# A change to a kernel

A Trainium2 kernel in raw Bass. Each change is traced through the code before it is run; then its result is given, and at the end why.

## The inputs

From the reference program:

~~~python
kernel_name = 'mk_flamingo_gated_d1_seqx_r4_95759a'
_drawn_inputs = setup_inputs
def setup_inputs(seed: int=0):
    np.random.seed(seed)
    _w = jnp.asarray
    def _rec_inputs():
        import jax
        import jax.numpy as jnp
        _rk = jax.random.key(seed)
        x = 7.22e-05 + 1 * jax.random.normal(jax.random.fold_in(_rk, 1), (16, 128, 512), jnp.float32)
        _lenS = 128 - jax.random.randint(jax.random.fold_in(_rk, 7), (16,), 0, max(1, 128 // 4) + 1, jnp.int32)
        _lenS2 = 128 - jax.random.randint(jax.random.fold_in(_rk, 8), (16,), 0, max(1, 128 // 4) + 1, jnp.int32)
        _ctx_2048P = jax.random.normal(jax.random.fold_in(_rk, 11), (16, 16, 512), jnp.float32)
        _ctx_2048c = jax.random.dirichlet(jax.random.fold_in(_rk, 511), 0.3 * jnp.ones((16,), jnp.float32), (16, 128))
        _ctx_2048t = jnp.einsum('bsk,bkd->bsd', _ctx_2048c, _ctx_2048P)
        _ctx_2048t = _ctx_2048t * jax.lax.rsqrt(jnp.mean(jnp.square(_ctx_2048t)) + 1e-12) * 0.953939
        ctx_2048 = 4.13588e-05 + 0.999923 * (_ctx_2048t + 0.3 * jax.random.normal(jax.random.fold_in(_rk, 611), (16, 128, 512), jnp.float32))
        _g = jax.random.normal(jax.random.fold_in(_rk, 9001), (2, 1), jnp.float32)
        _g = jnp.sign(_g) * jnp.maximum(jnp.abs(_g), 1.0) + (_g == 0) * 1.0
        g_xattn = _g[0]
        g_ffn = _g[1]
        return (x, ctx_2048, g_xattn, g_ffn)
    x, ctx_2048, g_xattn, g_ffn = _rec_inputs()
    def _L0_xattn_setup():
        import jax, jax.numpy as jnp
        import numpy as np
        N_HEAD = 8
        key = jax.random.key(seed)
        k1, k2, k3 = jax.random.split(key, 3)
        b, d, m = (4, 256, 512)
        c, n = (256, 512)
        q = jax.random.normal(k1, (b, d, m), dtype=jnp.float32)
        k = jax.random.normal(k2, (d // d * b, d, n), dtype=jnp.float32).reshape(b, d, n)
        v = jax.random.normal(k3, (b, c, n), dtype=jnp.float32)
        return {'q': q, 'k': k, 'v': v}
    _L0_xattn_all = _L0_xattn_setup()
    _L0_xattn_in = {k: v for k, v in _L0_xattn_all.items() if k in ()}
    del _L0_xattn_all
    def _L0_ffn_setup():
        import jax, jax.numpy as jnp
        import numpy as np
        B, S, H, E = (4, 512, 512, 8)
        key = jax.random.key(seed)
        k_x, k_wg, k_w, k_b = jax.random.split(key, 4)
        x = jax.random.normal(k_x, (B, S, H), dtype=jnp.float32)
        wg = jax.random.normal(k_wg, (H, E), dtype=jnp.float32) * (1.0 / np.sqrt(H))
        W = jax.random.normal(k_w, (E, H, H), dtype=jnp.float32) * (1.0 / np.sqrt(H))
        b = jax.random.normal(k_b, (E, H), dtype=jnp.float32) * 0.01
        return {'x': x, 'wg': wg, 'W': W, 'b': b}
    _L0_ffn_all = _L0_ffn_setup()
    _L0_ffn_in = {k: v for k, v in _L0_ffn_all.items() if k in ('wg', 'W', 'b')}
    del _L0_ffn_all
    return {'x': x, 'ctx_2048': ctx_2048, 'g_xattn': g_xattn, 'g_ffn': g_ffn, 'L0_ffn_wg': _L0_ffn_in['wg'], 'L0_ffn_W': _L0_ffn_in['W'], 'L0_ffn_b': _L0_ffn_in['b']}
def setup_inputs(seed=0):
    import zlib
    import numpy as np
    out = dict(_drawn_inputs(seed))
    spreads = {}
    factors = {'L0_ffn_b': 8.0}
    for name, (base, spread) in spreads.items():
        noise = np.random.default_rng([zlib.crc32(name.encode()), seed]).standard_normal(out[name].shape)
        drawn = base * np.exp(spread * noise) if base else spread * noise
        out[name] = jnp.asarray(drawn.astype(out[name].dtype))
    for name, factor in factors.items():
        out[name] = (out[name] * factor).astype(out[name].dtype)
    return out
~~~

## The kernel

This version passes the check below. Parts that the changes do not touch are left out, as marked.

~~~python
import concourse.bass as bass
from concourse import mybir
from contextlib import ExitStack
F32, BF16, I32, U32 = mybir.dt.float32, mybir.dt.bfloat16, mybir.dt.int32, mybir.dt.uint32
ALU = mybir.AluOpType
ACT = mybir.ActivationFunctionType
AX = mybir.AxisListType
NB, ROWS, DM = 16, 128, 512
NH, DH = 8, 16
NG, NJ = 2, 4
NC = DM // 128
STEPS = NG * NC
# ... lines 13 to 15 left out
KA = 128
EPS = 1e-5
NE = 8
NT = NB * ROWS
CAP = NT
NSLOT = NT // 128 + NE - 1
NONE = 2 * NT
# ... lines 23 to 34 stand in the diff
    def __init__(self, eng, sem):
        self.eng, self.sem, self.base, self.n = eng, sem, 0, 0
    def add(self, op):
        op.then_inc(self.sem, 1)
        self.n += 1
    def settle(self):
        self.eng.wait_ge(self.sem, self.base + self.n)
def wait(eng, sem, value):
    if not isinstance(value, int) or value > 0:
        eng.wait_ge(sem, value)
# ... lines 45 to 64 stand in the diff
        def sb(name, shape, dt=F32):
            return ctx.enter_context(nc.sbuf_tensor(name, shape, dt))
        def sem(name):
            return ctx.enter_context(nc.semaphore(name))
        parts_dram = nc.dram_tensor("parts_dram", [NB, 2, NP, ROWS, DM], BF16, kind="Internal").ap()
        recs_dram = nc.dram_tensor("recs_dram", [NT, REC], F32, kind="Internal").ap()
        table_dram = nc.dram_tensor("table_dram", [NE * CAP, 1], I32, kind="Internal").ap()
        table_blocks = table_dram.rearrange("(k p) o -> k (p o)", p=128)
        identity = sb("identity", [128, 128])
        earlier = sb("earlier", [128, 128], BF16)
# ... lines 75 to 77 left out
        gates = sb("gates", [128, 4])
# ... lines 79 to 82 left out
        expert_iota = sb("expert_iota", [128, NE])
        block_iota = sb("block_iota", [128, NE, NB])
# ... lines 85 to 91 stand in the diff
        xp_in = sb("xp_in", [128, DM])
        k_in = sb("k_in", [128, DM])
        v_in = sb("v_in", [128, NC, NG, NJ, DH])
        x_in = sb("x_in", [128, DM])
# ... lines 96 to 98 left out
        q_stack = sb("q_stack", [128, 2, NG, NJ, DM], BF16)
# ... lines 100 to 105 stand in the diff
        low_num = sb("low_num", [128, DM])
        high_num = sb("high_num", [128, DM])
        num = sb("num", [128, DM])
        den = sb("den", [128, DM])
# ... lines 110 to 116 stand in the diff
        rs1 = sb("rs1", [128, 3])
        st2 = sb("st2", [128, 6])
        mv2 = sb("mv2", [128, 2])
        rs2 = sb("rs2", [128, 3])
        logits = sb("logits", [128, NE])
# ... lines 122 to 127 left out
        gate_inv = sb("gate_inv", [128, 1])
        onehot = sb("onehot", [128, NE], BF16)
        place = sb("place", [128, NE])
# ... lines 131 to 134 left out
        count = sb("count", [128, NE])
# ... lines 136 to 149 left out
        slot_f = sb("slot_f", [128, 4])
        slot_block = sb("slot_block", [128, 1], I32)
        slot_expert = sb("slot_expert", [1, 128], I32)
        slot_tokens = sb("slot_tokens", [32, 128], I32)
        slot_tokens_f = sb("slot_tokens_f", [32, 128])
        token_cols = sb("token_cols", [128, 32], I32)
        ps_scores = ctx.enter_context(nc.psum_tensor("ps_scores", [128, 2, 2, DM], F32))
        ps_ring = ctx.enter_context(nc.psum_tensor("ps_ring", [128, 2, DM], F32))
        ps_pv = ctx.enter_context(nc.psum_tensor("ps_pv", [128, NG, DM], F32))
# ... lines 159 to 165 left out
        w_loaded = sem("w_loaded")
# ... lines 167 to 173 stand in the diff
        gates_ready = sem("gates_ready")
        ln1_stats, ln1_rstd, qn_ready = sem("ln1_stats"), sem("ln1_rstd"), sem("qn_ready")
        high_cast, mid_cast = sem("high_cast"), sem("mid_cast")
# ... lines 177 to 188 stand in the diff
        onehot_ready, dest_ready, gate_ready = sem("onehot_ready"), sem("dest_ready"), sem("gate_ready")
        dve_chain, pool_chain = sem("dve_chain"), sem("pool_chain")
        bias_in = sem("bias_in")
        slots_ready, expert_ready = sem("slots_ready"), sem("expert_ready")
        tokens_in, tokens_f, cols_ready = sem("tokens_in"), sem("tokens_f"), sem("cols_ready")
# ... lines 194 to 196 left out
        y_stored = [sem(f"y_stored{r}") for r in range(NREC)]
# ... lines 198 to 207 stand in the diff
            start = after_first() if after_first else None
# ... lines 209 to 221 left out
        def _(sp):
# ... lines 223 to 255 left out
            def load_shift(B, g):
                sp.wait_ge(shift_ready, B.b * 2 + (g + 1))
                for t in range(NP):
                    sp.dma_start(q_stack[KS + t:KS + t + 1, B.p, g].rearrange("o j (c m) -> o (j c) m", c=NC),
                                 shift_parts[:, g, t]).then_inc(shift_in[g], 16)
            def load_weights(B):
                n = NC * NE * DM // NB
                sp.dma_start(w_sb[:].rearrange("p c e n -> p (c e n)")[:, bass.ds(B.b * n, n)],
                             w_t[bass.ds(B.b, 1)].rearrange("o p n -> (o p) n")).then_inc(w_loaded, 16)
# ... lines 265 to 271 stand in the diff
            sp.dma_start(wg_sb[:].rearrange("p c e -> p (c e)"), wg_t).then_inc(consts_in, 16)
            load_values(Batch(0, 0))
            load_rows_keys(Batch(0, 1))
            sp.wait_ge(dve_const, DVE_CONSTS)
            for g in range(NG):
                load_stack(Batch(0, 0), g)
# ... lines 278 to 293 stand in the diff
                    load_stack(B.plus(2), 0)
                if not isinstance(B.b, int) or B.b + 4 < NB:
                    load_rows_keys(B.plus(4))
                if nxt:
                    load_shift(B.plus(1), 0)
# ... lines 299 to 306 stand in the diff
            sp.dma_start(bias_sb.rearrange("p e n -> p (e n)"), bias.partition_broadcast(128)).then_inc(bias_in, 16)
            store_record(Batch(7, 1))
        @block.gpsimd
        def _(pool):
            chain = Chain(pool, pool_chain)
            steps = [lambda: nc.gpsimd.memset(identity[:], 0.0),
                     lambda: nc.gpsimd.affine_select(out=identity[:], in_=identity[:], compare_op=ALU.not_equal, fill=1.0,
                                                     base=0, pattern=[[-1, 128]], channel_multiplier=1),
                     lambda: nc.gpsimd.memset(earlier[:], 1.0),
                     lambda: nc.gpsimd.affine_select(out=earlier[:], in_=earlier[:], compare_op=ALU.is_gt, fill=0.0,
                                                     base=0, pattern=[[1, 128]], channel_multiplier=-1),
# ... lines 318 to 362 left out
            def lows(B):
                for s in range(2):
                    pool.wait_ge(mid_cast, B.b * 2 + (s + 1))
                    nc.gpsimd.tensor_tensor(parts[:, s, 2], resid[:, s], parts[:, s, 1], ALU.subtract).then_inc(low_ready, 1)
# ... lines 367 to 369 left out
            def add_attention(B):
                pool.wait_ge(high_read, B.b + 1)
                chain.add(nc.gpsimd.tensor_tensor(num[:], low_num[:], high_num[:], ALU.add))
# ... lines 373 to 385 stand in the diff
                                        ALU.subtract).then_inc(shift_ready, 1)
            def store_tokens(B):
                pool.wait_ge(dest_ready, B.b + 1)
                stand_alone(pool)
                if isinstance(B.b, int) and B.b == 0:
                    pool.wait_ge(table_set, 16)
                pool.indirect_dma_start(table_dram, bass.IndirectOffsetOnAxis(ap=dest_i[:, 0:1], axis=0),
                                        token_i[:], None).then_inc(table_out, 16)
            for n in range(3):
# ... lines 395 to 398 left out
                if n == 0:
# ... lines 400 to 425 stand in the diff
            add_attention(last)
            rstd2(last)
            store_tokens(last)
            pool.wait_ge(slots_ready, 1)
            pool.wait_ge(table_out, 16 * NB)
# ... lines 431 to 437 stand in the diff
                                        bass.IndirectOffsetOnAxis(ap=token_cols[:, s:s + 1], axis=0),
# ... lines 439 to 453 left out
        def _(act):
            act.wait_ge(consts_in, 16 * 3)
            nc.scalar.activation(gates[:, 2:4], gates[:, 0:2], ACT.Tanh).then_inc(gates_ready, 1)
            def norm1(B):
                act.wait_ge(ln1_rstd, B.b + 1)
                wait(act, rest_ready, B.b * 2)
# ... lines 460 to 470 stand in the diff
                    wait(act, parts_out, B.b * 16)
                    nc.scalar.copy(parts[:, s, 0], src[:]).then_inc(high_cast, 1)
            def cast_mid(B):
                for s in range(2):
                    act.wait_ge(rest_ready, B.b * 2 + (s + 1))
                    nc.scalar.copy(parts[:, s, 1], resid[:, s]).then_inc(mid_cast, 1)
# ... lines 477 to 483 left out
            def sum_gate(B):
                act.wait_ge(top_ready, B.b + 1)
                nc.scalar.activation(gate_exp[:], logits[:], ACT.Exp, bias=neg_top[:],
                                     accum_out=gate_sum[:]).then_inc(gate_summed, 1)
# ... lines 488 to 499 left out
            def emit(B, prev, prev2, nxt, prep):
                for k in range(STEPS):
                    exps(B, k)
                    if k == 1 and prev:
# ... lines 504 to 526 stand in the diff
                wait(act, y_full, s - 1)
                nc.scalar.copy(xt[:, r % 2].rearrange("p c n -> p (c n)"), ps_xt[:, r % 2]).then_inc(f_xt_ready, 1)
# ... lines 529 to 533 left out
        def _(dve):
            chain = Chain(dve, dve_chain)
            steps = [lambda: nc.vector.memset(v_ones[:].rearrange("p a c g j d -> p (a c g j d)"), 1.0),
# ... lines 537 to 539 left out
                     lambda: nc.vector.memset(zeros[:], 0.0),
# ... lines 541 to 547 stand in the diff
                      lambda: nc.vector.tensor_scalar(low_gate[:], low_half[:], gates[:, 2:3], None, ALU.mult),
                      lambda: nc.vector.tensor_scalar(high_gate[:], high_half[:], gates[:, 2:3], None, ALU.mult),
# ... lines 550 to 556 left out
            for e in range(NE):
# ... lines 558 to 577 stand in the diff
            def mean1(B):
                chain.settle()
                stand_alone(dve)
                nc.vector.bn_aggr(mv1[:], st1[:]).then_inc(ln1_stats, 1)
            def turn_sums(B, g):
                if g == 0:
                    dve.wait_ge(low_read, B.b + 1)
                else:
                    dve.wait_ge(pv_done, B.b * STEPS + STEPS)
                nc.vector.transpose(den_turned[:, g], ps_pv[:, g]).then_inc((low_turned, high_turned)[g], 1)
            def invert_sums(B, g):
                dve.wait_ge((low_turned, high_turned)[g], B.b + 1)
                at = DH if g == 0 else 0
                chain.add(nc.vector.reciprocal(recip[:, g], den_turned[:, g].rearrange("p (t c) -> p t c", c=32)[:, :, at]))
            def spread_sums(g):
                chain.settle()
                to = 0 if g == 0 else DH
                chain.add(nc.vector.tensor_copy(recip_turned[:].rearrange("p (t c) -> p t c", c=32)[:, :, to:to + DH],
                                                recip[:, g].unsqueeze(2).to_broadcast([128, DM // 32, DH])))
            def turn_back(B):
                chain.settle()
                wait(dve, x1_done, B.b)
# ... lines 600 to 615 stand in the diff
                chain.settle()
                nc.vector.tensor_scalar(neg_top[:], top[:, 0:1], -1.0, None, ALU.mult).then_inc(top_ready, 1)
                chain.add(nc.vector.max_index(top_at[:], top[:], logits[:]))
            def expert_number(B):
                chain.settle()
                chain.add(nc.vector.tensor_copy(top_f[:], top_at[:, 0:1]))
# ... lines 622 to 632 stand in the diff
                chain.add(nc.vector.tensor_tensor(place[:], place[:], onehot[:], ALU.mult))
            def sum_places(B):
                chain.settle()
                chain.add(nc.vector.reduce_sum(dest_f[:], place[:], AX.X))
            def number_tokens(B):
                chain.settle()
                wait(dve, table_out, B.b * 16)
                chain.add(nc.vector.tensor_copy(dest_i[:], dest_f[:]))
                chain.add(nc.vector.tensor_copy(token_i[:], token_f[:]))
            def next_tokens(B):
                chain.settle()
                nc.vector.tensor_scalar(token_f[:], token_f[:], float(ROWS), None, ALU.add).then_inc(dest_ready, 1)
            def invert_gate(B):
                dve.wait_ge(gate_summed, B.b + 1)
# ... lines 647 to 653 stand in the diff
                mean1(Batch(0, n))
# ... lines 655 to 755 stand in the diff
                                                block_iota[:], ALU.is_gt),
# ... lines 757 to 768 left out
            ):
# ... lines 770 to 781 stand in the diff
                e = nc.vector.value_load(slot_expert[0:1, bass.ds(s, 1)],
                                         min_val=0, max_val=NE - 1)
                dve.wait_ge(y_full, s + 1)
                nc.vector.tensor_tensor(y_sum[r % 2], ps_y[:, r % 2],
                                        bias_sb[:, bass.ds(e, 1)].rearrange("p o n -> p (o n)"), ALU.add).then_inc(y_read, 1)
# ... lines 787 to 795 left out
            for s in range(NSLOT // NREC * NREC, NSLOT):
# ... lines 797 to 817 stand in the diff
                g, c = divmod(k, NC)
                if c == 0 and jp == 0:
                    pe.wait_ge(shift_in[g], B.b * 48 + 48)
                wait(pe, exp_done, B.b * (2 * STEPS) + (2 * k + jp - 1))
                for j in (2 * jp, 2 * jp + 1):
                    last = nc.tensor.matmul(ps_scores[:, jp, j % 2], k_stack[0:KA, B.p, g, j, c * 128:(c + 1) * 128],
                                            q_stack[0:KA, B.p, g, j], start=True, stop=True)
                last.then_inc(scores_ready, 1)
            def values(B, k):
                g, c = divmod(k, NC)
                pe.wait_ge(exp_done, B.b * (2 * STEPS) + (2 * k + 2))
                if k == 0:
# ... lines 830 to 911 stand in the diff
                pe.wait_ge(rec_in[r], i * 16 + 16)
                wait(pe, f_xt_ready, s - 1)
                for c in range(NC):
                    last = nc.tensor.transpose(ps_xt[:, r % 2, c * 128:(c + 1) * 128], recs_in[r][:, c * 128:(c + 1) * 128],
                                               identity[:])
                last.then_inc(f_xt_full, 1)
# ... lines 918 to 968 left out
~~~

## The check

Each version is built for the chip and then run in the instruction-level simulator with its race detector on. The run must end, and the outputs must be finite and agree with the reference within bounds. A version can fail by a data race, a semaphore race, a deadlock, NaN or inf, wrong values, a read of memory that it has not written, or a refusal by the build. The simulator fills memory that was never written with NaN and refuses most reads of bytes that still belong to an earlier tile.

## Change 1, to the kernel above

~~~diff
--- before.py
+++ after.py
@@ -23,12 +23,14 @@
 REC = 2 * DM + 4
 NREC = 4
 QTERM = [0, 0, 0, 1, 1, 2]
-RING_FIRST, RING_BATCH = 34, 37
-DVE_BATCH, POOL_BATCH = 17, 11
+RING_FIRST, RING_BATCH = 33, 34
+DVE_BATCH, POOL_BATCH = 15, 15
 class Batch:
     def __init__(self, i, p):
         self.i, self.p = i + p // 2, p % 2
         self.b = self.i * 2 + self.p
+    def known(self, b):
+        return isinstance(self.b, int) and self.b == b
     def plus(self, n):
         return Batch(self.i, self.p + n) if n >= 0 else Batch(self.i - 1, self.p + n + 2)
 class Chain:
@@ -45,20 +47,16 @@
 def stand_alone(eng):
     eng.nop(nofuse=True)
 class Turns:
-    def __init__(self, B, ahead, rows):
-        if isinstance(B.b, int) and B.b == 0:
-            self.full0 = self.read0 = self.odd = RING_FIRST
-        else:
-            self.full0 = B.b * RING_BATCH + (2 * RING_FIRST - RING_BATCH)
-            self.read0 = B.b * (RING_BATCH - 1) + (2 * RING_FIRST - RING_BATCH + 1)
-            self.odd = B.p * RING_BATCH + RING_BATCH
-        self.rows_at = (6 * NC + 1 if ahead else 0) if rows else None
+    def __init__(self, base):
+        self.base = base
+    def at(self, n):
+        return self.base + n
     def slot(self, n):
-        return (self.odd + n) % 2
-    def fulls(self, n):
-        return self.full0 + n
-    def reads(self, n):
-        return self.read0 + (n - (self.rows_at is not None and n > self.rows_at))
+        return (RING_FIRST + n) % 2
+    def free(self, n):
+        return self.base + (n - 1)
+def ring_of(B):
+    return Turns(B.b * RING_BATCH + RING_FIRST)
 def build(nc, x_rows, x_perm, k_perm, v_t, w_t, wg_t, bias, g_attn, g_ffn, out):
     ctx = ExitStack()
     with ctx:
@@ -85,7 +83,6 @@
         up_to = sb("up_to", [128, NE, NE])
         slot_iota = sb("slot_iota", [128, 1])
         zeros = sb("zeros", [NP, NJ * DM], BF16)
-        mark = sb("mark", [1, 1])
         none_i = sb("none_i", [128, 128], I32)
         wg_sb = sb("wg_sb", [128, NC, NE])
         w_sb = sb("w_sb", [128, NC, NE, DM])
@@ -100,6 +97,7 @@
         k_stack = sb("k_stack", [128, 2, NG, NJ, DM], BF16)
         v_ones = sb("v_ones", [128, 2, NC, NG, NJ, 2 * DH])
         neg_max = sb("neg_max", [128, NG, NJ, NC])
+        shift = sb("shift", [NJ * NC, NG, 128])
         shift_rest = sb("shift_rest", [NJ * NC, NG, 128])
         shift_parts = sb("shift_parts", [NJ * NC, NG, NP, 128], BF16)
         probs = sb("probs", [128, 2, NJ, DM])
@@ -110,7 +108,7 @@
         den_turned = sb("den_turned", [128, NG, DM])
         recip = sb("recip", [128, NG, DM // 32])
         recip_turned = sb("recip_turned", [128, DM])
-        rec = sb("rec", [128, REC])
+        rec = sb("rec", [128, 2, REC])
         xt = sb("xt", [128, 2, NC, 128])
         st1 = sb("st1", [128, 6])
         mv1 = sb("mv1", [128, 2])
@@ -167,7 +165,7 @@
         parts_out = sem("parts_out")
         stack_in = [[sem(f"stack_in{p}{g}") for g in range(NG)] for p in range(2)]
         shift_in = [sem(f"shift_in{g}") for g in range(NG)]
-        rec_out = sem("rec_out")
+        rec_out = [sem(f"rec_out{p}") for p in range(2)]
         table_out = sem("table_out")
         pool_const = sem("pool_const")
         dve_const = sem("dve_const")
@@ -177,12 +175,14 @@
         rest_ready, low_ready = sem("rest_ready"), sem("low_ready")
         v_ready = sem("v_ready")
         ring_full, ring_free = sem("ring_full"), sem("ring_free")
-        rows_taken = sem("rows_taken")
+        rows_full, rows_taken = sem("rows_full"), sem("rows_taken")
+        logits_full, logits_taken = sem("logits_full"), sem("logits_taken")
+        ranks_full, ranks_taken = sem("ranks_full"), sem("ranks_taken")
+        experts_full, tokens_full = sem("experts_full"), sem("tokens_full")
         shift_ready = sem("shift_ready")
         scores_ready, exp_done, pv_done = sem("scores_ready"), sem("exp_done"), sem("pv_done")
         low_read, high_read = sem("low_read"), sem("high_read")
         low_turned, high_turned = sem("low_turned"), sem("high_turned")
-        shift_rest_ready = sem("shift_rest_ready")
         recip_ready, x1_done = sem("recip_ready"), sem("x1_done")
         ln2_stats, ln2_rstd, xn2_ready = sem("ln2_stats"), sem("ln2_rstd"), sem("xn2_ready")
         top_ready, gate_summed = sem("top_ready"), sem("gate_summed")
@@ -198,10 +198,8 @@
         DVE_CONSTS = 18
         POOL_CONSTS = 13
         block = ctx.enter_context(nc.Block())
-        start_turns, end_turns = Turns(Batch(0, 0), True, False), Turns(Batch(7, 1), False, True)
-        start_turns.full0 = start_turns.read0 = start_turns.odd = 0
-        end_turns.full0, end_turns.read0 = end_turns.fulls(3), end_turns.reads(3)
-        end_turns.odd += 3
+        start_turns = Turns(0)
+        rows_bank, ranks_bank = ps_pv[:, 0], ps_pv[:, 1]
         def rounds(eng, emit, after_first=None):
             for n in range(2):
                 emit(Batch(n // 2, n % 2), n > 0, False, True, True)
@@ -265,7 +263,7 @@
             def store_record(B):
                 sp.wait_ge(gate_ready, B.b + 1)
                 stand_alone(sp)
-                sp.dma_start(recs_dram[bass.ds(B.b * ROWS, ROWS)], rec[:]).then_inc(rec_out, 16)
+                sp.dma_start(recs_dram[bass.ds(B.b * ROWS, ROWS)], rec[:, B.p]).then_inc(rec_out[B.p], 16)
             load_rows_keys(Batch(0, 0))
             sp.dma_start(gates[:, 0:1], g_attn.partition_broadcast(128)).then_inc(consts_in, 16)
             sp.dma_start(gates[:, 1:2], g_ffn.partition_broadcast(128)).then_inc(consts_in, 16)
@@ -278,16 +276,16 @@
             load_rows_keys(Batch(1, 0))
             for g in range(NG):
                 load_stack(Batch(0, 1), g)
-            for g in range(NG):
-                load_shift(Batch(0, 0), g)
+            load_shift(Batch(0, 0), 0)
             sp.wait_ge(pool_const, POOL_CONSTS)
             sp.dma_start(table_dram.rearrange("(k p) o -> k (p o)", p=128), none_i[:]).then_inc(table_set, 16)
             load_values(Batch(0, 1))
             load_rows_keys(Batch(1, 1))
             def emit(B, prev, prev2, nxt, prep):
+                load_weights(B)
+                load_shift(B, 1)
                 if prev2:
                     store_record(B.plus(-2))
-                load_weights(B)
                 stack = not isinstance(B.b, int) or B.b + 2 < NB
                 load_residual(B)
                 if stack:
@@ -299,8 +297,6 @@
                 if stack:
                     load_stack(B.plus(2), 1)
                     load_values(B.plus(2))
-                if nxt:
-                    load_shift(B.plus(1), 1)
             rounds(sp, emit)
             store_record(Batch(7, 0))
             sp.wait_ge(scores_ready, 2 * STEPS * NB)
@@ -373,13 +369,24 @@
                 chain.settle()
                 pool.wait_ge(recip_ready, B.b + 1)
                 pool.wait_ge(x_loaded, B.b * 16 + 16)
-                wait(pool, rec_out, B.b * 16)
+                wait(pool, rec_out[B.p], B.i * 16)
+                if not isinstance(B.b, int):
+                    stand_alone(pool)
                 chain.add(nc.gpsimd.tensor_tensor(num[:], num[:], den[:], ALU.mult))
                 chain.settle()
-                nc.gpsimd.tensor_tensor(rec[:, DM:2 * DM], num[:], x_in[:], ALU.add).then_inc(x1_done, 1)
-            def split_rest(B, g):
-                pool.wait_ge(shift_rest_ready, B.b * 2 + (g + 1))
+                nc.gpsimd.tensor_tensor(rec[:, B.p, DM:2 * DM], num[:], x_in[:], ALU.add).then_inc(x1_done, 1)
+            def split_maxima(B, g):
+                if g == 1:
+                    pool.wait_ge(ring_free, ring_of(B).at(1 if B.known(NB - 1) else 2))
+                else:
+                    pool.wait_ge(ring_free, start_turns.at(18) if B.known(0) else ring_of(B.plus(-1)).at(19))
                 stand_alone(pool)
+                chain.add(nc.gpsimd.tensor_copy(shift_parts[:, g, 0], shift[:, g]))
+                chain.settle()
+                chain.add(nc.gpsimd.tensor_tensor(shift_rest[:, g], shift[:, g], shift_parts[:, g, 0], ALU.subtract))
+                chain.settle()
+                if not isinstance(B.b, int):
+                    stand_alone(pool)
                 chain.add(nc.gpsimd.tensor_copy(shift_parts[:, g, 1], shift_rest[:, g]))
                 chain.settle()
                 nc.gpsimd.tensor_tensor(shift_parts[:, g, 2], shift_rest[:, g], shift_parts[:, g, 1],
@@ -400,26 +407,25 @@
                     pool.wait_ge(dve_const, DVE_CONSTS)
                     copy_values(B)
                 if n == 1:
-                    split_rest(Batch(0, 0), 0)
+                    split_maxima(Batch(0, 0), 0)
             def emit(B, prev, prev2, nxt, prep):
                 if prep:
                     rstd1(B.plus(3))
-                if prev2:
-                    store_tokens(B.plus(-2))
+                split_maxima(B, 1)
                 if prev:
                     add_attention(B.plus(-1))
                 if prep:
                     rests(B.plus(3))
                 if prev:
                     rstd2(B.plus(-1))
+                if prev2:
+                    store_tokens(B.plus(-2))
                 if nxt:
-                    split_rest(B.plus(1), 0)
+                    split_maxima(B.plus(1), 0)
                 if prep:
                     lows(B.plus(3))
                 if nxt:
                     copy_values(B.plus(1))
-                    split_rest(B.plus(1), 1)
-            split_rest(Batch(0, 0), 1)
             rounds(pool, emit, lambda: (chain, chain.n, POOL_BATCH))
             last = Batch(7, 1)
             store_tokens(last.plus(-1))
@@ -431,7 +437,8 @@
             pool.indirect_dma_start(slot_tokens[:], None, table_blocks,
                                     bass.IndirectOffsetOnAxis(ap=slot_block[0:32, 0:1], axis=0),
                                     bounds_check=NE * CAP // 128 - 1, oob_is_err=False).then_inc(tokens_in, 16)
-            pool.wait_ge(rec_out, 16 * NB)
+            for p in range(2):
+                pool.wait_ge(rec_out[p], 16 * NB // 2)
             pool.wait_ge(cols_ready, 1)
             def gather(s, r):
                 pool.indirect_dma_start(recs_in[r], None, recs_dram,
@@ -460,11 +467,11 @@
                 nc.scalar.activation(qn[:], xp_in[:], ACT.Identity, bias=rs1[:, 2:3], scale=rs1[:, 1:2]).then_inc(qn_ready, 1)
             def norm2(B):
                 act.wait_ge(ln2_rstd, B.b + 1)
-                nc.scalar.activation(rec[:, 0:DM], rec[:, DM:2 * DM], ACT.Identity, bias=rs2[:, 2:3],
+                nc.scalar.activation(rec[:, B.p, 0:DM], rec[:, B.p, DM:2 * DM], ACT.Identity, bias=rs2[:, 2:3],
                                      scale=rs2[:, 1:2]).then_inc(xn2_ready, 1)
-            def take_rows(B, u, n):
-                act.wait_ge(ring_full, u.fulls(n + 1))
-                nc.scalar.copy(xt[:, 0].rearrange("p c n -> p (c n)"), ps_ring[:, u.slot(n)]).then_inc(rows_taken, 1)
+            def take_rows(B):
+                act.wait_ge(rows_full, B.b + 1)
+                nc.scalar.copy(xt[:, 0].rearrange("p c n -> p (c n)"), rows_bank).then_inc(rows_taken, 1)
             def cast_high(B):
                 for s, (src, ready, value) in enumerate(((qn, qn_ready, B.b + 1), (k_in, xk_in, B.b * 32 + 32))):
                     act.wait_ge(ready, value)
@@ -504,23 +511,23 @@
                         read_high(B.plus(-1))
                     if k == 1 and prep:
                         norm1(B.plus(3))
+                    if k == 1 and prev2:
+                        sum_gate(B.plus(-2))
                     if k == 2 and prep:
                         cast_high(B.plus(3))
-                    if k == 4 and prev:
+                    if k == 3 and prev:
                         norm2(B.plus(-1))
-                    if k == 5 and prev:
-                        u = Turns(B, nxt, prev)
-                        take_rows(B.plus(-1), u, u.rows_at)
+                    if k == 4 and prep:
+                        cast_mid(B.plus(3))
                     if k == 5:
                         read_low(B)
-                    if k == 4 and prep:
-                        cast_mid(B.plus(3))
-                    if k == 7 and prev:
-                        sum_gate(B.plus(-1))
+                    if k == 6 and prev:
+                        take_rows(B.plus(-1))
             rounds(act, emit)
+            sum_gate(Batch(7, 0))
             read_high(Batch(7, 1))
             norm2(Batch(7, 1))
-            take_rows(Batch(7, 1), end_turns, 0)
+            take_rows(Batch(7, 1))
             sum_gate(Batch(7, 1))
             def evacuate(s, r):
                 act.wait_ge(f_xt_full, s + 1)
@@ -541,7 +548,7 @@
                      lambda: nc.vector.memset(low_half[:], 0.0)]
             steps += [lambda j=j: nc.vector.memset(low_half[32 * j:32 * j + DH], 1.0) for j in range(NJ)]
             steps += [lambda: nc.vector.tensor_scalar(high_half[:], low_half[:], -1.0, 1.0, ALU.mult, ALU.add),
-                      lambda: nc.vector.memset(rec[:, 2 * DM:REC], 0.0),
+                      lambda: nc.vector.memset(rec[:, :, 2 * DM:REC], 0.0),
                       lambda: nc.vector.memset(rec_buf[:], 0.0),
                       lambda: nc.vector.memset(slot_tokens_f[:], float(NONE)),
                       lambda: nc.vector.tensor_copy(slot_tokens[:], slot_tokens_f[:]),
@@ -558,20 +565,15 @@
                 chain.add(nc.vector.memset(up_to[:, e, 0:e + 1], 1.0))
             chain.settle()
             dve.wait_ge(pool_const, POOL_CONSTS)
-            def maximum(B, u, n, k, c):
+            def maximum(u, n, k, c):
                 g, j = divmod(k, NJ)
-                dve.wait_ge(ring_full, u.fulls(n + 1))
+                dve.wait_ge(ring_full, u.at(n + 1))
                 nc.vector.tensor_reduce(neg_max[:, g, j, c:c + 1], ps_ring[:, u.slot(n)], AX.X, ALU.max,
                                         negate=True).then_inc(ring_free, 1)
-            def split_maxima(B, u, n, g):
-                src = ps_ring[0:NJ * NC, u.slot(n), 0:128]
-                dve.wait_ge(ring_full, u.fulls(n + 1))
+            def take_maxima(B, u, n, g):
+                dve.wait_ge(ring_full, u.at(n + 1))
                 wait(dve, shift_in[g], B.b * 48)
-                chain.add(nc.vector.tensor_copy(shift_parts[:, g, 0], src))
-                chain.settle()
-                nc.vector.tensor_tensor(shift_rest[:, g], src, shift_parts[:, g, 0], ALU.subtract).then_inc(ring_free, 1)
-                dve.wait_ge(ring_free, u.reads(n + 1))
-                nc.vector.memset(mark[:], 0.0).then_inc(shift_rest_ready, 1)
+                nc.vector.tensor_copy(shift[:, g], ps_ring[0:NJ * NC, u.slot(n), 0:128]).then_inc(ring_free, 1)
             def stats1(B):
                 dve.wait_ge(xk_in, B.b * 32 + 32)
                 chain.add(nc.vector.bn_stats(st1[:], xp_in[:]))
@@ -600,16 +602,16 @@
                 nc.vector.transpose(den[:], recip_turned[:]).then_inc(recip_ready, 1)
             def stats2(B):
                 dve.wait_ge(x1_done, B.b + 1)
-                chain.add(nc.vector.bn_stats(st2[:], rec[:, DM:2 * DM]))
+                chain.add(nc.vector.bn_stats(st2[:], rec[:, B.p, DM:2 * DM]))
             def mean2(B):
                 chain.settle()
                 stand_alone(dve)
                 nc.vector.bn_aggr(mv2[:], st2[:]).then_inc(ln2_stats, 1)
-            def take_logits(B, u, n):
-                dve.wait_ge(ring_full, u.fulls(n + 1))
-                nc.vector.tensor_copy(logits[:], ps_ring[:, u.slot(n), 0:NE]).then_inc(ring_free, 1)
-            def find_top(B, u, n):
-                dve.wait_ge(ring_free, u.reads(n + 1))
+            def take_logits(B):
+                dve.wait_ge(logits_full, B.b + 1)
+                nc.vector.tensor_copy(logits[:], rows_bank[:, 0:NE]).then_inc(logits_taken, 1)
+            def find_top(B):
+                dve.wait_ge(logits_taken, B.b + 1)
                 stand_alone(dve)
                 chain.add(nc.vector.max(top[:], logits[:]))
             def find_expert(B):
@@ -622,11 +624,11 @@
             def mark_expert(B):
                 chain.settle()
                 nc.vector.tensor_scalar(onehot[:], expert_iota[:], top_f[:], None, ALU.is_equal).then_inc(onehot_ready, 1)
-            def take_ranks(B, u, n):
-                dve.wait_ge(ring_full, u.fulls(n + 1))
-                chain.add(nc.vector.tensor_tensor(place[:], ps_ring[:, u.slot(n), 0:NE], count[:], ALU.add))
-                chain.settle()
-                nc.vector.tensor_tensor(count[:], count[:], ps_ring[:, u.slot(n), NE:2 * NE], ALU.add).then_inc(ring_free, 1)
+            def take_ranks(B, bank):
+                dve.wait_ge(ranks_full, B.b + 1)
+                chain.add(nc.vector.tensor_tensor(place[:], bank[:, 0:NE], count[:], ALU.add))
+                chain.settle()
+                nc.vector.tensor_tensor(count[:], count[:], bank[:, NE:2 * NE], ALU.add).then_inc(ranks_taken, 1)
             def mask_places(B):
                 chain.settle()
                 dve.wait_ge(onehot_ready, B.b + 1)
@@ -647,7 +649,7 @@
                 chain.add(nc.vector.reciprocal(gate_inv[:], gate_sum[:]))
             def store_gate(B):
                 chain.settle()
-                nc.vector.tensor_scalar(rec[:, 2 * DM:2 * DM + 1], gate_inv[:], gates[:, 3:4], None,
+                nc.vector.tensor_scalar(rec[:, B.p, 2 * DM:2 * DM + 1], gate_inv[:], gates[:, 3:4], None,
                                         ALU.mult).then_inc(gate_ready, 1)
             for n in range(2):
                 stats1(Batch(0, n))
@@ -655,101 +657,105 @@
             n = 0
             for k in range(STEPS):
                 for c in range(NC):
-                    maximum(Batch(0, 0), start_turns, n + c, k, c)
-                n += NC
-                if k % NC == NC - 1:
-                    split_maxima(Batch(0, 0), start_turns, n, k // NC)
+                    maximum(start_turns, n, k, c)
                     n += 1
+                    if (k, c) == (NC, 0):
+                        take_maxima(Batch(0, 0), start_turns, n, 0)
+                        n += 1
                 if k == NC - 1:
                     stats1(Batch(1, 0))
                     mean1(Batch(1, 0))
             def emit(B, prev, prev2, nxt, prep):
-                u, n = Turns(B, nxt, prev), 0
+                u, n = ring_of(B), 0
                 for k in range(STEPS):
                     for c in range(NC):
+                        at = k, c
                         if nxt:
-                            maximum(B.plus(1), u, n, k, c)
+                            maximum(u, n, k, c)
                             n += 1
-                        at = k, c
+                        if at == (0, 0):
+                            take_maxima(B, u, n, 1)
+                            n += 1
+                        if at == (NC, 0) and nxt:
+                            take_maxima(B.plus(1), u, n, 0)
+                            n += 1
                         if prep and at == (0, 0):
                             stats1(B.plus(3))
                         if prep and at == (0, 1):
                             mean1(B.plus(3))
                         if prev2:
-                            before = B.plus(-2)
-                            if at == (0, 0):
-                                mask_places(before)
+                            routed = B.plus(-2)
                             if at == (0, 1):
-                                sum_places(before)
+                                take_logits(routed)
                             if at == (0, 2):
-                                number_tokens(before)
+                                find_top(routed)
                             if at == (0, 3):
-                                next_tokens(before)
-                                invert_gate(before)
+                                find_expert(routed)
+                            if at == (1, 0):
+                                expert_number(routed)
+                            if at == (1, 1):
+                                mark_expert(routed)
+                            if at == (2, 0):
+                                invert_gate(routed)
+                            if at == (2, 1):
+                                store_gate(routed)
+                            if at == (3, 0):
+                                take_ranks(routed, ranks_bank)
+                            if at == (3, 1):
+                                mask_places(routed)
+                            if at == (3, 2):
+                                sum_places(routed)
+                            if at == (3, 3):
+                                number_tokens(routed)
+                            if at == (4, 1):
+                                next_tokens(routed)
+                        if prev:
+                            attended = B.plus(-1)
                             if at == (0, 3):
-                                store_gate(before)
-                        if prev:
-                            before = B.plus(-1)
+                                turn_sums(attended, 1)
                             if at == (1, 0):
-                                turn_sums(before, 1)
+                                invert_sums(attended, 1)
+                            if at == (1, 1):
+                                spread_sums(1)
                             if at == (1, 2):
-                                invert_sums(before, 1)
-                            if at == (1, 3):
-                                spread_sums(1)
-                            if at == (2, 0):
-                                turn_back(before)
+                                turn_back(attended)
+                            if at == (3, 1):
+                                stats2(attended)
                             if at == (3, 2):
-                                stats2(before)
-                            if at == (3, 3):
-                                mean2(before)
-                            if at == (6, 3):
-                                take_logits(before, u, n)
-                                n += 1
-                            if at == (7, 0):
-                                find_top(before, u, n - 2 if nxt else n - 1)
-                            if at == (7, 1):
-                                find_expert(before)
-                            if at == (7, 2):
-                                expert_number(before)
-                            if at == (7, 3):
-                                mark_expert(before)
-                        if at == (5, 3) and prev:
-                            n += 1
-                        if at == (6, 0):
+                                mean2(attended)
+                        if at == (5, 3):
                             turn_sums(B, 0)
                         if at == (6, 1):
                             invert_sums(B, 0)
                         if at == (6, 2):
                             spread_sums(0)
-                    if k % NC == NC - 1 and nxt:
-                        split_maxima(B.plus(1), u, n, k // NC)
-                        n += 1
-                if prev:
-                    take_ranks(B.plus(-1), u, n)
             rounds(dve, emit, lambda: (chain, chain.n, DVE_BATCH))
-            last, u = Batch(7, 1), end_turns
+            def choose(B):
+                take_logits(B)
+                find_top(B)
+                find_expert(B)
+                expert_number(B)
+                mark_expert(B)
+            def finish(B, bank):
+                invert_gate(B)
+                store_gate(B)
+                take_ranks(B, bank)
+                mask_places(B)
+                sum_places(B)
+                number_tokens(B)
+                next_tokens(B)
+            last = Batch(7, 1)
+            choose(last.plus(-1))
             turn_sums(last, 1)
             invert_sums(last, 1)
             spread_sums(1)
             turn_back(last)
-            def finish(B):
-                mask_places(B)
-                sum_places(B)
-                number_tokens(B)
-                next_tokens(B)
-                invert_gate(B)
-                store_gate(B)
-            finish(last.plus(-1))
+            finish(last.plus(-1), ps_ring[:, 0])
             stats2(last)
             mean2(last)
-            take_logits(last, u, 1)
-            find_top(last, u, 1)
-            find_expert(last)
-            expert_number(last)
-            mark_expert(last)
-            take_ranks(last, u, 2)
-            finish(last)
-            dve.wait_ge(ring_free, u.reads(3))
+            choose(last)
+            finish(last, ps_ring[:, 1])
+            dve.wait_ge(ranks_taken, NB)
             for step in (
                 lambda: nc.vector.scalar_tensor_tensor(counts_n[:], expert_iota[:], -float(CAP), count[:], ALU.mult, ALU.add),
                 lambda: nc.vector.tensor_tensor(fill[:], counts_n[:].unsqueeze(2).to_broadcast([128, NE, NB]),
@@ -770,12 +776,12 @@
                 chain.add(step())
                 chain.settle()
             nc.vector.tensor_copy(slot_block[:], slot_f[:, 2:3]).then_inc(slots_ready, 1)
-            dve.wait_ge(ring_full, u.fulls(4))
-            nc.vector.tensor_copy(slot_expert[:], ps_ring[0:1, u.slot(3), 0:128]).then_inc(expert_ready, 1)
+            dve.wait_ge(experts_full, 1)
+            nc.vector.tensor_copy(slot_expert[:], ps_ring[0:1, 0, 0:128]).then_inc(expert_ready, 1)
             dve.wait_ge(tokens_in, 16)
             nc.vector.tensor_copy(slot_tokens_f[:], slot_tokens[:]).then_inc(tokens_f, 1)
-            dve.wait_ge(ring_full, u.fulls(5))
-            nc.vector.tensor_copy(token_cols[:], ps_ring[:, u.slot(4), 0:32]).then_inc(cols_ready, 1)
+            dve.wait_ge(tokens_full, 1)
+            nc.vector.tensor_copy(token_cols[:], ps_ring[:, 1, 0:32]).then_inc(cols_ready, 1)
             dve.wait_ge(bias_in, 16)
             dve.wait_ge(expert_ready, 1)
             def combine(s, i, r):
@@ -797,21 +803,16 @@
                 combine(s, s // NREC, s % NREC)
         @block.tensor
         def _(pe):
-            def turn_free(B, u, n):
-                if u.rows_at is not None and u.rows_at == n - 2:
-                    pe.wait_ge(rows_taken, B.b)
-                else:
-                    wait(pe, ring_free, u.reads(n - 1))
             def scores_for_max(B, u, n, k, chunks=range(NC)):
                 g, j = divmod(k, NJ)
                 if j == 0 and 0 in chunks:
                     pe.wait_ge(stack_in[B.p][g], B.i * (16 * 10) + 16 * 10)
                 for c in chunks:
-                    turn_free(B.plus(-1), u, n + c)
+                    wait(pe, ring_free, u.free(n + c))
                     nc.tensor.matmul(ps_ring[:, u.slot(n + c)], q_stack[0:KA, B.p, g, j, c * 128:(c + 1) * 128],
                                      k_stack[0:KA, B.p, g, j], start=True, stop=True).then_inc(ring_full, 1)
             def turn_maxima(B, u, n, g):
-                pe.wait_ge(ring_free, u.reads(n))
+                pe.wait_ge(ring_free, u.free(max(n, 1)))
                 nc.tensor.transpose(ps_ring[0:NJ * NC, u.slot(n), 0:128], neg_max[:, g].rearrange("p j c -> p (j c)"),
                                     identity[:]).then_inc(ring_full, 1)
             def scores(B, k, jp):
@@ -830,82 +831,82 @@
                     pe.wait_ge(v_ready, B.b + 1)
                 if c == 0:
                     wait(pe, (low_turned, high_read)[g], B.b)
+                    if not isinstance(B.b, int) or B.b > 1:
+                        pe.wait_ge((logits_taken, ranks_taken)[g], B.b - 1)
                 for j in range(NJ):
                     last = nc.tensor.matmul(ps_pv[32 * j:32 * j + 32, g], v_ones[:, B.p, c, g, j], probs[:, k % 2, j],
                                             start=c == 0, stop=c == NC - 1)
                 last.then_inc(pv_done, 1)
-            def turn_rows(B, u, n):
+            def turn_rows(B):
                 pe.wait_ge(xn2_ready, B.b + 1)
-                turn_free(B.plus(1), u, n)
+                pe.wait_ge(low_turned, B.b + (1 if B.known(NB - 1) else 2))
                 for c in range(NC):
-                    last = nc.tensor.transpose(ps_ring[:, u.slot(n), c * 128:(c + 1) * 128], rec[:, c * 128:(c + 1) * 128],
+                    last = nc.tensor.transpose(rows_bank[:, c * 128:(c + 1) * 128], rec[:, B.p, c * 128:(c + 1) * 128],
                                                identity[:])
-                last.then_inc(ring_full, 1)
-            def route(B, u, n):
-                turn_free(B.plus(1), u, n)
+                last.then_inc(rows_full, 1)
+            def route(B):
                 pe.wait_ge(rows_taken, B.b + 1)
                 for c in range(NC):
-                    last = nc.tensor.matmul(ps_ring[:, u.slot(n), 0:NE], xt[:, 0, c], wg_sb[:, c], start=c == 0,
-                                            stop=c == NC - 1)
-                last.then_inc(ring_full, 1)
-            def rank(B, u, n):
+                    last = nc.tensor.matmul(rows_bank[:, 0:NE], xt[:, 0, c], wg_sb[:, c], start=c == 0, stop=c == NC - 1)
+                last.then_inc(logits_full, 1)
+            def rank(B, bank):
                 pe.wait_ge(onehot_ready, B.b + 1)
-                turn_free(B.plus(1), u, n)
                 for m, left in enumerate((earlier, ones_bf)):
-                    last = nc.tensor.matmul(ps_ring[:, u.slot(n), m * NE:(m + 1) * NE], left[:], onehot[:], start=True,
-                                            stop=True)
-                last.then_inc(ring_full, 1)
+                    last = nc.tensor.matmul(bank[:, m * NE:(m + 1) * NE], left[:], onehot[:], start=True, stop=True)
+                last.then_inc(ranks_full, 1)
             pe.wait_ge(pool_const, POOL_CONSTS)
             pe.wait_ge(dve_const, DVE_CONSTS)
             pe.wait_ge(consts_in, 16 * 3)
             n = 0
             for k in range(STEPS):
-                scores_for_max(Batch(0, 0), start_turns, n, k)
-                n += NC
-                if k % NC == NC - 1:
-                    turn_maxima(Batch(0, 0), start_turns, n, k // NC)
+                for c in range(NC):
+                    scores_for_max(Batch(0, 0), start_turns, n - c, k, (c,))
                     n += 1
+                    if (k, c) == (NC, 0):
+                        turn_maxima(Batch(0, 0), start_turns, n, 0)
+                        n += 1
             def emit(B, prev, prev2, nxt, prep):
-                u, n = Turns(B, nxt, prev), 0
+                u, n = ring_of(B), 0
                 for k in range(STEPS):
                     scores(B, k, 0)
                     if nxt:
                         scores_for_max(B.plus(1), u, n, k, (0,))
+                        n += 1
+                    if k == 0:
+                        turn_maxima(B, u, n, 1)
+                        n += 1
+                    if k == NC and nxt:
+                        turn_maxima(B.plus(1), u, n, 0)
+                        n += 1
                     scores(B, k, 1)
                     if nxt:
-                        scores_for_max(B.plus(1), u, n, k, (1, 2))
+                        scores_for_max(B.plus(1), u, n - 1, k, (1, 2))
+                        n += 2
                     if k > 0:
                         values(B, k - 1)
                     elif prev:
                         values(B.plus(-1), STEPS - 1)
+                    if k == 2 and prev2:
+                        pe.wait_ge(high_read, B.b)
+                        rank(B.plus(-2), ranks_bank)
+                    if k == 6 and prev:
+                        turn_rows(B.plus(-1))
                     if nxt:
-                        scores_for_max(B.plus(1), u, n, k, (3,))
-                        n += NC
-                    if k == 3 and nxt:
-                        turn_maxima(B.plus(1), u, n, 0)
-                        n += 1
-                    if k == 5 and prev:
-                        turn_rows(B.plus(-1), u, n)
-                        n += 1
-                    if k == 6 and prev:
-                        route(B.plus(-1), u, n)
-                        n += 1
-                    if k == 7 and nxt:
-                        turn_maxima(B.plus(1), u, n, 1)
+                        scores_for_max(B.plus(1), u, n - 3, k, (3,))
                         n += 1
                     if k == 7 and prev:
-                        rank(B.plus(-1), u, n)
+                        route(B.plus(-1))
             rounds(pe, emit)
-            last, u = Batch(7, 1), end_turns
+            last = Batch(7, 1)
             values(last, STEPS - 1)
-            turn_rows(last, u, 0)
-            route(last, u, 1)
-            rank(last, u, 2)
+            rank(last.plus(-1), ps_ring[:, 0])
+            turn_rows(last)
+            route(last)
+            rank(last, ps_ring[:, 1])
             pe.wait_ge(slots_ready, 1)
-            pe.wait_ge(ring_free, u.reads(3))
-            nc.tensor.transpose(ps_ring[0:1, u.slot(3), 0:128], slot_f[:, 3:4], identity[:]).then_inc(ring_full, 1)
+            nc.tensor.transpose(ps_ring[0:1, 0, 0:128], slot_f[:, 3:4], identity[:]).then_inc(experts_full, 1)
             pe.wait_ge(tokens_f, 1)
-            nc.tensor.transpose(ps_ring[:, u.slot(4), 0:32], slot_tokens_f[:], identity[0:32, 0:32]).then_inc(ring_full, 1)
+            nc.tensor.transpose(ps_ring[:, 1, 0:32], slot_tokens_f[:], identity[0:32, 0:32]).then_inc(tokens_full, 1)
             pe.wait_ge(expert_ready, 1)
             pe.wait_ge(w_loaded, 16 * NB)
             def turn_slot(s, i, r):
~~~

### Trace

1. The diff, hunk by hunk.
 - Constants: `RING_FIRST, RING_BATCH = 33, 34`; `DVE_BATCH, POOL_BATCH = 15, 15`; `Batch.known` added.
 - `Turns`: holds only `base`; `slot(n) = (RING_FIRST + n) % 2`, `free(n) = base + n - 1`; `ring_of(B)` has base `34*b + 33`.
 - Buffers: `mark` gone, `shift` added, `rec` gets two halves.
 - Semaphores: `rec_out` per half; `rows_full`, `logits_*`, `ranks_*`, `experts_full`, `tokens_full` added; `shift_rest_ready` gone.
 - `start_turns = Turns(0)`; `rows_bank` and `ranks_bank` are the halves of `ps_pv`.
 - SP: order of `load_shift`, `load_weights` and `store_record`; `rec[:, B.p]`.
 - Pool: `split_maxima` takes over the whole split from SBUF; `rec` halves; `store_tokens` moves.
 - ACT: `take_rows` from `rows_bank`; `sum_gate` one batch later.
 - DVE: `take_maxima` copies to `shift`; routing is moved to batch B-2.
 - PE: the ring carries only scores and maxima; rows, logits and ranks go to `ps_pv`; the tail uses `ps_ring`.

2. Chain counts. Pool's `split_maxima` now has three `chain.add` calls, where `split_rest` had one. Two calls per batch give +4, and 11 + 4 = 15. DVE's old `split_maxima` had one `chain.add`, twice per batch, and `take_maxima` has none: 17 - 2 = 15. Both constants agree.

3. Ring counts. The prologue issues 8 x 4 = 32 score products and one turn after `(NC, 0)`, 33 in all. A middle batch issues 32 products, `turn_maxima(B, u, n, 1)` and `turn_maxima(B.plus(1), u, n, 0)`: 34. The last batch issues one. The bases 33, 67, 101 match the increments of both `ring_full` and `ring_free`, since each item has one of each.
 PE's index arithmetic: at prologue step k, chunk c, it passes `n - c` and the function adds `c`, giving n. In a batch, `n - 1` with chunks (1, 2) gives n and n+1; `n - 3` with chunk 3 gives n. At k = 0 the order is item 0 for c=0, item 1 the turn, then 2, 3, 4. DVE takes `(0,0)`, then `take_maxima`, then c=1..3: the same order.

4. Ring slots. Does every item alternate banks, as `free(n)` needs? `free` waits for the reads of all items up to two back, so it protects a bank only if the preceding item is in the other bank.
 Middle boundary: batch b ends at n = 33, slot (33+33)%2 = 0. The next starts at n = 0, slot 33%2 = 1. These alternate.
 Prologue: `slot` does not use `base`, so n = 0 is in slot 1, n = 1 in slot 0, and n = 32 in (33+32)%2 = 1.
 Batch 0: `ring_of(Batch(0,0))` has base 33, and n = 0 is in slot 33%2 = 1.
 So global items 32 and 33 fall in the same bank, `ps_ring[:, 1]`. The old code set `start_turns.odd = 0`, and that line is removed by the diff.

5. What orders item 33's write after item 32's read? The writer is `scores_for_max(B.plus(1), u, 0, 0, (0,))`, behind `wait(pe, ring_free, u.free(n + c))` = 33 + (0 - 1) = 32. That count is reached when DVE has read items 0 to 31. The read of item 32 is `maximum(start_turns, 32, 7, 3)`, which reduces `ps_ring[:, 1]` and raises `ring_free` to 33. The wait does not cover it.

6. Could another wait cover it? Between the two PE instructions stand `scores(B, 0, 0)` and the wait on `stack_in[1][0]`.
 `scores` waits for `shift_in[0]` to reach 48. Those DMAs follow `shift_ready` 1, from Pool's `split_maxima(Batch(0,0), 0)`, which waits for `start_turns.at(18)` = 18 on `ring_free`. That is item 17, long before item 32. The `exp_done` wait is for -1 and is not emitted.
 `stack_in[1][0]` belongs to batch 1, whose `stats1` and `mean1` come before the DVE prologue loop. `load_stack`'s body and SP's neighbouring lines are partly left out, but the only printed signal that DVE gives at item 32 is `ring_free`. The next waiters on it are PE's turn at n = 1 (33) and Pool's `ring_of(B).at(2)` = 35, both after item 33 on PE.

7. Does the race have room to happen? `ring_free` becomes 32 when DVE completes item 31's read. DVE then starts the 512-wide reduction of item 32 from bank 1, and PE may start writing item 33 into bank 1 at the same moment. The Trainium skill's PSUM page states that a TensorE write and a VectorE read on one bank and quadrant at once raise `PSUM_COLLISION` and that colliding readers mostly get wrong data. Both cover all 128 partitions. The finding is an unordered write after read, on one bank.

8. Is anything met earlier, inside the prologue? Item 17's turn waits `free(17)` = 16, so `neg_max[:, 0]` is complete, and its slot 0 was last used by item 15, which is read. `take_maxima` at item 17 waits `ring_full` 18. Pool then waits for 18. `shift` is written by DVE at exactly that item before Pool reads it. No cycle appears.

9. `rows_bank` in a middle batch. `turn_rows(B-1)` at k = 6 waits `low_turned` >= b + 1, raised by `turn_sums(B, 0)` at (5,3), itself behind `low_read`. So both readers of `ps_pv[:, 0]` are done. `values(B, 0)` of the following batch waits `logits_taken` for the batch that `route` served. `rank` waits `high_read` >= b before writing `ps_pv[:, 1]`; the matching DVE read `turn_sums(attended, 1)` at (0,3) precedes `mark_expert` at (1,1), which raises the awaited `onehot_ready`. `values` at c == 0, g = 1 waits `ranks_taken`. These close.

10. Deadlock around these waits. `route(b-2)` is issued at k = 7 of batch b-1, and `take_logits` at (0,1) of batch b. `values(B, 0)` at k = 1 then waits on it; the ring items that DVE needs up to (0,1) are ones that PE issued at k = 0. `turn_sums(B, 0)` at (5,3) needs items PE issued at k = 5, before `turn_rows`. `load_shift(B, 1)` stands early in SP's batch, before the wait on `gate_ready`, and PE needs it at k = 4. No cycle is found in the printed lines.

11. Tail. `rank(last.plus(-1), ps_ring[:, 0])` follows a final turn in slot 33%2 = 1, whose `free(1)` = base wait covers all earlier reads, so bank 0 is free. `rank(last, ps_ring[:, 1])` waits `onehot_ready` 16, from DVE after its read of that turn. The experts transpose into bank 0 waits `slots_ready`, after the ranks were read. These close.

12. Space: `shift` adds 1 KiB and the second half of `rec` 4112 bytes per partition. The total cannot be formed because declarations are left out.

13. Weighing. The certain fault is at the prologue boundary: items 32 and 33 share bank 1, and the wait for 32 does not include item 32's read. It holds on every schedule as a missing order and is met before batch 0's first score product for batch 1 finishes. The forecast is a data race on `ps_ring[:, 1]` between PE's write and DVE's reduction.

Verdict before the run: it fails with a data race (chance of passing: 4 in 100).

### Result

The version failed with a data race.

~~~text
PsumBankConflict: PSUM bank conflict (core 0): DVE READ(ps_ring) and the earlier PE WRITE(ps_ring) both use PSUM bank 5, partitions 0-31, and nothing orders them: the earlier instruction is PE instruction #36 and engine DVE is only synchronized with PE instructions through #33.
Prior Instruction I-3849 :  PE Matmult wait:S[ring_free]>=32 out=[dt.float32@ps_ring_set+512:[[1024, 128], [1, 512]]] in=[dt.bfloat16@k_stack_set+4096:[[8192, 128], [1, 512]], dt.bfloat16@q_stack_set+4096:[[8192, 128], [1, 128]]] start_tensor_calc=True stop_tensor_calc=True tile_size=(128, 128) tile_position=(0, 0)  update:S[ring_full]++1
Current Instruction I-2320 : DVE TensorReduce wait:S[ring_full]>=33 out=[dt.float32@neg_max_set+31:[[32, 128], [1, 1]]] in=[dt.float32@ps_ring_set+512:[[1024, 128], [1, 512]]] op=AluOpType.max axis=AxisListType.X negate=True  update:S[ring_free]++1
~~~

## Trying a fix

Steps 4 to 6 found this fault. PE instruction #36, I-3849, behind `ring_free>=32`, is item 33; DVE's I-2320, behind `ring_full>=33`, is item 32. Both address `ps_ring_set+512`, since `slot` ignores `base`. A repair can make global items alternate banks across the prologue boundary.

~~~diff
--- before.py
+++ after.py
@@ -53,5 +53,5 @@
         return self.base + n
     def slot(self, n):
-        return (RING_FIRST + n) % 2
+        return ((self.base if isinstance(self.base, int) else RING_FIRST) + n) % 2
     def free(self, n):
         return self.base + (n - 1)
~~~

The prologue now runs from bank 0 to bank 0 at item 32, and batch 0 opens in bank 1, so `ring_free>=32` covers item 31, the last user of that bank. `RING_BATCH` is 34, so loop batches keep odd parity and the tail's fixed banks still fit. No count or space changes. What remains is a second fault in left-out lines that the early stop hid, which keeps the chance below certainty. Chance of passing: 80 in 100.

The patched version passed the check.

The run confirms the parity repair in the simulator; the patched version was not run on a chip. It cures the fault: the prologue's slots now follow its own base, and no wait, semaphore or part of the change is given up. The branch for a base that is not an `int` relies on `RING_BATCH` staying even, which the run does not test with any other value.

## Why change 1 failed

The rule comes from the code: a wait for the reads of items up to two back protects a bank only while consecutive items alternate. Before the change, the 34 prologue items started from `start_turns.odd = 0` and ended in bank 1, and batch 0 began at 34 % 2 = 0. The Trainium skill's PSUM page says that such a collision raises an error and mostly gives readers wrong data, so on a chip the results can be wrong.

The trace in hindsight. Steps 4 and 5 decided it and hold: the shared slot, and a wait that leaves out the read it would have to cover. Step 6's ordering check is borne out by the run, which found nothing that orders the two accesses. Steps 6 and 12 touch left-out lines and say so, and step 10 limits itself to the printed ones. The pass of the patched version, which differs from the failing one only in the slot parity, supports the closings of steps 8 to 11 in the simulator.

To carry over. When a two-bank ring waits for the reads of all but the preceding item, and a change alters an item count or the slot formula, compute the banks of the last item before and the first item after each boundary, from the prologue to the first batch and from batch to batch, and check that they differ.
